# A change to a kernel

A Trainium2 kernel in raw Bass. Each change is traced through the code before it is run; then its result is given, and at the end why.

## The inputs

From the reference program:

~~~python
kernel_name = 'mk_adj_resnorm_d2_adj_r2_c6b4b3'
~~~

The reference program's inputs, by name, type and shape:

~~~text
x: float32 [5120, 64]
adj: float32 [5120, 5120]
L0_gnn_W_u: float32 [64, 64]
L0_gnn_diag_u: float32 [2048]
L0_gnn_par_u: float32 [2]
L0_gnn_W_i: float32 [64, 64]
L0_gnn_diag_i: float32 [3072]
L0_gnn_par_i: float32 [2]
L0_gnn_ln_gamma: float32 [64]
L0_gnn_ln_beta: float32 [64]
L1_gnn_weight: float32 [64, 64]
L1_gnn_bias: float32 [64]
~~~

## The kernel

This version passes the check below. Parts that the changes do not touch are left out, as marked.

~~~python
from contextlib import ExitStack
import concourse.bass as bass
from concourse import mybir
F32 = mybir.dt.float32
BF16 = mybir.dt.bfloat16
U8 = mybir.dt.uint8
U16 = mybir.dt.uint16
ALU = mybir.AluOpType
ACT = mybir.ActivationFunctionType
AX = mybir.AxisListType.X
P = 128
N = 5120
D = 64
N_USERS = 2048
MAX_NEIGH = 100
LN_EPS = 1e-5
BLOCKS = N // P
CHUNK = 512
CHUNKS = N // CHUNK
PER_CHUNK = CHUNK // P
UNIT = 5
UNITS = BLOCKS // UNIT
WIDE = UNIT * CHUNK
RING = 4
A_TILES = BLOCKS * CHUNKS // UNIT
RESIDENT = 5
PAIRS = BLOCKS // 2
TURNED = 4
TURNS = WIDE // P // TURNED
HALF = CHUNK // 2
RANKS = 2 * UNIT
UNSCALE = float(2 ** (127 - MAX_NEIGH))
BIG = 128.0
SHIFT = BIG - MAX_NEIGH - 1
FULL = CHUNKS - RESIDENT
LEFT, RIGHT, BOTH = (0, HALF), (HALF, CHUNK), (0, CHUNK)
B_PRODUCTS = (((0, 0, LEFT), (1, 1, LEFT)), ((0, 0, RIGHT), (1, 1, RIGHT)), ((2, 0, LEFT), (3, 1, LEFT)),
              ((2, 0, RIGHT), (3, 1, RIGHT)), ((4, 0, LEFT), (4, 1, RIGHT)))
WIDE_PRODUCTS = ((0, 0, BOTH), (1, 1, BOTH), (2, 0, BOTH), (3, 1, BOTH), (4, 0, LEFT), (4, 1, RIGHT))
EARLY = UNITS // 2
LATE = [(0, 0), (0, 1), (0, 2), (1, 0), (1, 1), (1, 2), (0, 3), (1, 3)] + [
    (jc, g) for jc in range(2, RESIDENT) for g in range(EARLY)]
LATE_0 = RESIDENT * EARLY
AHEAD = 4
COMPLETE = {jc: LATE_0 + max(n for n, (c, _) in enumerate(LATE) if c == jc) for jc in range(RESIDENT)}
TURN_Y_AFTER = {29: 0, 31: 1, 34: 2, 38: 3}
COPY_Y_AFTER = {29: 0, 31: 1, 35: 2, 39: 3}
LAST_STD_AFTER = {33: 0, 35: 1, 37: 2}
LAST_NORM_AFTER = {32: ((0, 0),), 34: ((0, 1), (1, 0)), 36: ((1, 1), (2, 0)), 38: ((2, 1),)}
E_STEPS0 = 2
CONSTS = 14
NORM_STEPS = 20
LAST_STEPS = 8
def adjacency_layers(
    nc, x_rows, x_cols, adj_rows, adj_cols, w_layer0, w_layer1, per_node, rows_rep, pars_rep, out
):
    w_spill = nc.dram_tensor("w_spill", [FULL, UNITS, P, WIDE], U8, kind="Internal").ap()
    ctx = ExitStack()
    with ctx:
        def sb(name, shape, dt):
            return ctx.enter_context(nc.sbuf_tensor(name, shape, dt))
        def sem(name):
            return ctx.enter_context(nc.semaphore(name))
        adj = sb("adj", [P, RING, WIDE], F32)
        halves = sb("halves", [P, 4, WIDE], BF16)
        w_bytes = sb("w_bytes", [P, PAIRS * BLOCKS * P], U8)
        stage = sb("stage", [P, 2, WIDE], U8)
        X = sb("X", [P, BLOCKS, D], F32)
# ... lines 69 to 76 left out
        ident = sb("ident", [P, P], F32)
# ... lines 78 to 89 left out
        w0 = t[0:D, 0:2, :].rearrange("p two d -> p (two d)")
        xwT = halves[:, 0:2, :].rearrange("p s c -> p (s c)").bitcast(F32)
        more_stage = hi_mid[:, 0:PAIRS, :].rearrange("p b d -> p (b d)").bitcast(U8)
        stages = [stage[:, 0, :], stage[:, 1, :], more_stage[:, 0:WIDE], more_stage[:, WIDE:2 * WIDE]]
        e_all = hi_mid[:, :, :].bitcast(F32)
        tT = hi_mid[:, :, :].rearrange("p b d -> p (b d)").bitcast(F32)
        psum = ctx.enter_context(nc.psum_tensor("psum", [P, 8 * CHUNK], F32))
        def bank(b, n=1):
            return psum[:, b * CHUNK:(b + n) * CHUNK]
        H_BANK, TURN_BANK = 5, 6
        def turn_bank(at):
            return 5 + (at % 3 if at < 2 * TURNS - 1 else 1)
        gamma, beta, bias = (reps[:, i, :].unsqueeze(1).to_broadcast([P, PER_CHUNK, D]) for i in range(3))
        xT_in = sem("xT_in")
        inputs_in = sem("inputs_in")
        small_in = sem("small_in")
        adj_in = [sem(f"adj_in{s}") for s in range(RING)]
        consts_made = sem("consts_made")
        xw_made = sem("xw_made")
# ... lines 109 to 111 left out
        e_step = sem("e_step")
        e_staged = sem("e_staged")
        tiles_used = sem("tiles_used")
        tT_copied = sem("tT_copied")
        t_turned = sem("t_turned")
        t_made = sem("t_made")
# ... lines 118 to 121 left out
        masks_made = sem("masks_made")
        ranks_made = sem("ranks_made")
        ranks_out = sem("ranks_out")
        spilled = [sem(f"spilled{i}") for i in range(len(stages))]
# ... lines 126 to 139 left out
        def chunk_rows(j):
            return X[:, bass.ds(j * PER_CHUNK, PER_CHUNK), :]
        def unit_at(k):
            return (k + UNITS // 2) % UNITS
        bytes_v = w_bytes[:, :].rearrange("p (q r) -> p q r", q=PAIRS)
        def resident_bytes(jc, g):
            return bytes_v[:, bass.ds(PER_CHUNK * jc, PER_CHUNK), g * UNIT * P:(g + 1) * UNIT * P]
        def resident_weights(k):
            return halves[:, k % 4, :].bitcast(U16).rearrange("p (q r) -> p q r", q=PER_CHUNK)
        def loaded_bytes(i):
            return lambda k: adj[:, 2 * i + k // 4, :].bitcast(U8)[:, k % 4 * WIDE:(k % 4 + 1) * WIDE]
        def loaded_weights(k):
            return halves[:, k % 4, :].bitcast(U16)
        def weights_of(place, b, c0, c1, resident):
            if resident:
                return halves[:, place, :].rearrange("p (q b c) -> p q b c", q=PER_CHUNK, b=UNIT)[
                    :, c0 // P:c1 // P, b, :]
            return halves[:, place, b * CHUNK + c0:b * CHUNK + c1]
        def loaded_wait(pair, i):
            def waits(eng, k):
                if k % 4 < 2:
                    eng.wait_ge(bytes_in[2 * i + k // 4], 16 * (pair + 1))
            return waits
        @block.sync
        def _(sp):
            for dst, src in ((w0, w_layer0), (xT, x_cols)):
                sp.dma_start(dst, src).then_inc(xT_in, 16)
            for dst, src in ((nodes[:, :], per_node), (pars[:, :], pars_rep), (X[:, :, :], x_rows)):
                sp.dma_start(dst, src).then_inc(inputs_in, 16)
            TILE = P * WIDE
            rows_flat = adj_rows.rearrange("n p c -> (n p c)")
            cols_flat = adj_cols.rearrange("j g p c -> (j g p c)")
            def load_tile(source, at, s):
                sp.dma_start(adj[:, s, :], source[bass.ds(at, TILE)].rearrange("(p c) -> p c", p=P))\
                    .then_inc(adj_in[s], 16)
            for s in range(RING):
                load_tile(rows_flat, s * TILE, s)
            for dst, src in ((reps[:, :, :], rows_rep), (w1[:, :], w_layer1)):
                sp.dma_start(dst, src).then_inc(small_in, 16)
            with sp.Fori(1, A_TILES // RING) as turn:
                at = [sp.snap(turn * (RING * TILE) + s * TILE) for s in range(RING)]
                free = [sp.snap(RING * turn + (s - RING + 1)) for s in range(RING)]
                masked = [sp.snap(2 * turn + (s - 1)) for s in range(2)]
                for s in range(RING):
                    sp.wait_ge(tiles_used, free[s])
                    if s < 2:
                        sp.wait_ge(row_masks, masked[s])
                    load_tile(rows_flat, at[s], s)
            sp.wait_ge(row_masks, 2 * PAIRS)
            for g in range(RING):
                sp.wait_ge(tiles_used, A_TILES + g - RING + 1)
                load_tile(cols_flat, g * TILE, g)
            with sp.Fori(1, CHUNKS * UNITS // RING) as turn:
                at = [sp.snap(turn * (RING * TILE) + s * TILE) for s in range(RING)]
                free = [sp.snap(RING * turn + (A_TILES + s - RING + 1)) for s in range(RING)]
                for s in range(RING):
                    sp.wait_ge(tiles_used, free[s])
                    load_tile(cols_flat, at[s], s)
            sp.wait_ge(tiles_used, A_TILES + CHUNKS * UNITS)
            for spill in spilled:
                sp.wait_ge(spill, 16 * FULL * UNITS // len(stages))
            for n in range(2 * (CHUNKS - RESIDENT)):
                s, g = n % RING, 4 - n % 2 * 4
                if n >= RING:
                    converted = (RESIDENT * UNITS + (n - RING + 1) * 4) // 2
                    sp.wait_ge(w_by_dve, converted)
                    sp.wait_ge(w_by_act, converted)
                sp.dma_start(adj[:, s, :].bitcast(U8).rearrange("p (g c) -> p g c", g=4),
                             w_spill[n // 2, g:g + 4, :, :].rearrange("g p c -> p g c")).then_inc(bytes_in[s], 16)
            parts = ((0, CHUNKS - 2), (CHUNKS - 2, CHUNKS))
            for a, b in parts:
                sp.wait_ge(last_step, LAST_STEPS * b)
                rows = slice(a * PER_CHUNK, b * PER_CHUNK)
                sp.dma_start(out[:, rows, :], X[:, rows, :]).then_inc(stored, 16)
            sp.wait_ge(stored, 16 * len(parts))
        @block.gpsimd
        def _(pool):
# ... lines 217 to 220 left out
            def select(tile, compare, fill):
                nc.gpsimd.affine_select(out=tile[:, :], in_=tile[:, :], compare_op=compare, fill=fill, base=0,
                                        pattern=[[1, P]], channel_multiplier=-1).then_inc(consts_made, 1)
# ... lines 224 to 230 left out
            select(rest_w, ALU.not_equal, -BIG)
            pool.wait_ge(e_step, E_STEPS0 + 3 * (PAIRS // (2 * PER_CHUNK) + 1))
            for i in range(2):
                nc.gpsimd.tensor_copy(e_now[:, i, :], e_all[:, PAIRS * i, :]).then_inc(e_staged, 1)
            pool.wait_ge(e_step, E_STEPS0 + 3 * (CHUNKS // 2))
            with pool.Fori(1, PAIRS) as pair:
# ... lines 237 to 242 left out
        def _(pe):
            pe.wait_ge(xT_in, 16 * 2)
            pe.wait_ge(consts_made, CONSTS)
            for c in range(CHUNKS):
                w = w0[:, D:2 * D] if c < (N - N_USERS) // CHUNK else w0[:, 0:D]
                nc.tensor.matmul(bank(c // 2)[c % 2 * D:c % 2 * D + D, :], w, xT[:, c * CHUNK:(c + 1) * CHUNK],
                                 start=True, stop=True).then_inc(xw_made, 1)
            for k in range(CHUNKS // 2):
                pe.wait_ge(xwT_copied, k + 1)
                if k >= 3:
                    pe.wait_ge(e_step, E_STEPS0 + 3 * (k - 3) + 2)
                for q in range(PER_CHUNK):
                    at = k * CHUNK + q * P
                    last = nc.tensor.transpose(bank(5 + k % 3)[:, q * P:(q + 1) * P], xwT[:, at:at + P], ident[:, :])
                last.then_inc(xw_turned, 1)
            def tile_times_e(pair, s, first, final, turns=()):
                i, half = s // 2, s % 2
                if half == 0:
                    pe.wait_ge(e_staged, 2 * pair + i + 1)
                pe.wait_ge(adj_in[s], 16 * (pair + 1))
                for k in range(UNIT):
                    c = half * UNIT + k
                    low_row = c % 2 * D
                    last = nc.tensor.matmul(
                        bank(c // 2)[low_row:low_row + D, :], e_now[:, i, :], adj[:, s, k * CHUNK:(k + 1) * CHUNK],
                        start=first and i == 0, stop=final and i == 1, skip_group_check=True)
                    if k == UNIT - 1:
                        last.then_inc(tiles_used, 1)
                    if c % 2 and turns:
                        turn_rows(*turns.pop(0))
            def turn_rows(pair, at, first=False):
                half, n = at // TURNS, at % TURNS
                if n == 0:
                    pe.wait_ge(row_counts, 2 * pair + half + 1)
                if not (first and at < 2):
                    pe.wait_ge(row_bytes, 2 * TURNS * pair + at - 1)
                for b in range(TURNED):
                    cols = slice((TURNED * n + b) * P, (TURNED * n + b + 1) * P)
                    to = bank(turn_bank(at))[:, b * P:(b + 1) * P]
                    nc.tensor.matmul(to, halves[:, 2 + half, cols], minus_ident[:, :], start=True, stop=False)
                    last = nc.tensor.matmul(to, halves[:, half, cols], big_ident[:, :], start=False, stop=True)
                last.then_inc(rows_turned, 1)
            def pair_a(pair, first, final):
                before = [] if first else [(pair - 1, TURNS + n) for n in range(TURNS)]
                tile_times_e(pair, 0, first, final, before)
                tile_times_e(pair, 1, first, final, before)
                turns = [(pair, n, first) for n in range(TURNS)]
                tile_times_e(pair, 2, first, final, turns)
                tile_times_e(pair, 3, first, final, turns)
            pair_a(0, True, False)
            with pe.Fori(1, PAIRS - 1) as pair:
                pair_a(pair, False, False)
            pair_a(PAIRS - 1, False, True)
            for n in range(TURNS):
                turn_rows(PAIRS - 1, TURNS + n)
            for k in range(CHUNKS // 2):
                pe.wait_ge(tT_copied, k + 1)
                if k == 0:
                    pe.wait_ge(row_bytes, 2 * TURNS * PAIRS)
                if k >= 3:
                    pe.wait_ge(t_made, 2 * (k - 2))
                for q in range(PER_CHUNK):
                    last = nc.tensor.transpose(bank(5 + k % 3)[:, q * P:(q + 1) * P],
                                               tT[:, k * CHUNK + q * P:k * CHUNK + (q + 1) * P], ident[:, :])
                last.then_inc(t_turned, 1)
            pe.wait_ge(t_made, CHUNKS)
            def turn_h(s, first):
                pe.wait_ge(hT_copied, s + 1)
                if not first:
                    pe.wait_ge(norm_step, (s - 1) * NORM_STEPS + 1)
                for q in range(PER_CHUNK):
                    last = nc.tensor.transpose(bank(TURN_BANK)[:, q * P:(q + 1) * P], hT[:, q * P:(q + 1) * P],
                                               ident[:, :])
                last.then_inc(h_turned, 1)
            def turn_y(jc, first=False):
                pe.wait_ge(yT_copied, jc + 1)
                if not first:
                    pe.wait_ge(last_step, LAST_STEPS * (jc - 1) + 1)
                for q in range(PER_CHUNK):
                    last = nc.tensor.matmul(bank(TURN_BANK)[:, q * D:(q + 1) * D], hT[:, q * P:(q + 1) * P], w1[:, :],
                                            start=True, stop=True)
                last.then_inc(o_made, 1)
            def weights_times_x(g, place, out_bank, first, final, resident):
                for b in range(UNIT):
                    nc.tensor.matmul(out_bank, hi_mid[:, UNIT * g + b, :], weights_of(place, b, 0, CHUNK, resident),
                                     start=first and b == 0, stop=False, skip_group_check=True)
                for b, upper, (c0, c1) in WIDE_PRODUCTS:
                    last = nc.tensor.matmul(out_bank[upper * D:(upper + 1) * D, c0:c1], low[:, UNIT * g + b, :],
                                            weights_of(place, b, c0, c1, resident),
                                            start=False, stop=final and b >= UNIT - 3, skip_group_check=True)
                last.then_inc(w_used, 1)
            def resident_unit(u, jc, g):
                pe.wait_ge(w_by_act if u % 2 else w_by_dve, u // 2 + 1)
                weights_times_x(g, u % 4, bank(jc), g == EARLY, u == COMPLETE[jc], True)
            def adj_times_t(g, products):
                for b, upper, (c0, c1) in products:
                    last = nc.tensor.matmul(
                        bank(H_BANK)[upper * D:(upper + 1) * D, c0:c1], t[:, UNIT * g + b, :],
                        adj[:, g % RING, b * CHUNK + c0:b * CHUNK + c1],
                        start=g == 0 and b < 2 and c0 == 0, stop=g == UNITS - 1 and b >= 2, skip_group_check=True)
                return last
            def chunk_b(s, ranks, first=False, second=False):
                for g in range(UNITS):
                    pe.wait_ge(adj_in[g % RING], 16 * (A_TILES // RING) + 16 * (2 * s + g // RING + 1))
                    if ranks:
                        pe.wait_ge(masks_made, s * UNITS + g + 1)
                    if g == 0 and not first:
                        pe.wait_ge(hT_copied, s)
                    for b in range(UNIT if ranks else 0):
                        for half in range(2):
                            n = 2 * (UNIT * g + b) + half
                            if not (first and n < 2):
                                pe.wait_ge(ranks_out, s * RANKS * UNITS + n - 1)
                            to = bank(half)[:, 0:HALF]
                            if n < 2:
                                nc.tensor.matmul(to, minus_ident[:, :], shift[:, :].to_broadcast([P, HALF]),
                                                 start=True, stop=False, skip_group_check=True)
                            else:
                                g_, b_ = (g, b - 1) if b else (g - 1, UNIT - 1)
                                at = b_ * CHUNK + half * HALF
                                nc.tensor.matmul(to, rest_w[:, :], halves[:, g_ % RING, at:at + HALF],
                                                 start=False, stop=False, skip_group_check=True)
                            at = b * CHUNK + half * HALF
                            nc.tensor.matmul(to, rank_w[:, :], halves[:, g % RING, at:at + HALF], start=False,
                                             stop=True, skip_group_check=True).then_inc(ranks_made, 1)
                        last = adj_times_t(g, B_PRODUCTS[b])
                    if not ranks:
                        last = adj_times_t(g, WIDE_PRODUCTS)
                    last.then_inc(tiles_used, 1)
                    if g == 0 and not first:
                        turn_h(s - 1, second)
                    if not ranks and g % 2:
                        jc, n = s - FULL, g // 2
                        if s == FULL and g == 1:
                            pe.wait_ge(norm_step, (FULL - 1) * NORM_STEPS)
                            pe.wait_ge(ranks_out, FULL * RANKS * UNITS)
                        if s == FULL and n == EARLY - 1:
                            pe.wait_ge(norm_step, FULL * NORM_STEPS)
                        resident_unit(EARLY * jc + n, jc, EARLY + n)
            chunk_b(0, True, first=True)
# ... lines 383 to 396 left out
            def loaded_chunk(jc, parity):
                for k in range(UNITS):
                    if k == 0:
                        pe.wait_ge(yT_copied, jc - 1)
                    pe.wait_ge(w_by_act if k % 2 else w_by_dve, jc * (UNITS // 2) + k // 2 + 1)
                    weights_times_x(unit_at(k), k % 4, bank(parity), k == 0, k == UNITS - 1, False)
                    if k == 1:
                        turn_y(jc - 1)
# ... lines 405 to 410 left out
        def _(act):
            nc.scalar.preload_act_table_set("sqrt_and_others")
            for k in range(CHUNKS // 2):
                act.wait_ge(xw_made, 2 * k + 2)
                nc.scalar.activation(xwT[:, k * CHUNK:(k + 1) * CHUNK], bank(k), ACT.Copy).then_inc(xwT_copied, 1)
            def write_row_bytes(pair, half):
                for n in range(TURNS):
                    at = half * TURNS + n
                    act.wait_ge(rows_turned, 2 * TURNS * pair + at + 1)
                    nc.scalar.activation(w_bytes[:, bass.ds(pair * (BLOCKS * P) + at * CHUNK, CHUNK)],
                                         bank(turn_bank(at)), ACT.Relu).then_inc(row_bytes, 1)
            write_row_bytes(0, 0)
            with act.Fori(1, PAIRS) as pair:
                write_row_bytes(pair - 1, 1)
                write_row_bytes(pair, 0)
            act.wait_ge(tiles_used, A_TILES)
            for k in range(CHUNKS // 2):
                nc.scalar.activation(tT[:, k * CHUNK:(k + 1) * CHUNK], bank(k), ACT.Copy).then_inc(tT_copied, 1)
            write_row_bytes(PAIRS - 1, 1)
            def std(n, steps, of_step, made):
                act.wait_ge(of_step, steps)
                nc.scalar.activation(rstd[:, n, :], sums[:, n, :], ACT.Sqrt, bias=eps[:, :], scale=1.0 / D)\
                    .then_inc(made, 1)
            def convert(u, to, source):
                if u is not None:
                    act.wait_ge(w_used, u - 3)
                nc.scalar.activation(to, source, ACT.Copy, scale=128.0).then_inc(w_by_act, 1)
            def copy_h(s, first=False):
                act.wait_ge(tiles_used, A_TILES + (s + 1) * UNITS)
                if not first:
                    act.wait_ge(h_turned, s)
                nc.scalar.activation(hT[:, :], bank(H_BANK), ACT.Copy).then_inc(hT_copied, 1)
            def chunk_b(s, ranks, first=False, early_0=False):
                for g in range(UNITS):
                    if not ranks and g in (0, 3):
                        jc, n = s - FULL, 1 if g == 0 else 3
                        convert(None if early_0 else EARLY * jc + n, resident_weights(n), resident_bytes(jc, EARLY + n))
                    if ranks:
                        place = g % len(stages)
                        if not (first and g < len(stages)):
                            act.wait_ge(spilled[place], 16 * (s * (UNITS // len(stages)) + g // len(stages)))
                        for n in range(RANKS):
                            at = s * RANKS * UNITS + g * RANKS + n
                            act.wait_ge(ranks_made, at + 1)
                            nc.scalar.activation(stages[place][:, n * HALF:(n + 1) * HALF], bank(n % 2)[:, 0:HALF],
                                                 ACT.Relu).then_inc(ranks_out, 1)
                        act.wait_ge(ranks_out, s * RANKS * UNITS + (g + 1) * RANKS)
                        act.dma_start(w_spill[bass.ds(s, 1), g, :, :].rearrange("a p c -> p (a c)"),
                                      stages[place]).then_inc(spilled[place], 16)
                    if not first and g == 2:
                        std(0, (s - 1) * NORM_STEPS + 5, norm_step, std_made)
                    if not first and g == 4:
                        std(1, (s - 1) * NORM_STEPS + 14, norm_step, std_made)
            act.wait_ge(t_turned, CHUNKS // 2)
            chunk_b(0, True, first=True)
            copy_h(0, first=True)
            with act.Fori(1, FULL) as s:
                chunk_b(s, True)
                copy_h(s)
            act.wait_ge(row_bytes, 2 * TURNS * PAIRS)
            act.wait_ge(ranks_made, FULL * RANKS * UNITS)
            chunk_b(FULL, False, early_0=True)
            copy_h(FULL)
# ... lines 474 to 477 left out
            def copy_y(jc, used, of_bank):
                act.wait_ge(w_used, used)
                if isinstance(jc, int) and jc == 0:
                    act.wait_ge(h_turned, CHUNKS)
                else:
                    act.wait_ge(o_made, jc)
                nc.scalar.activation(hT[:, :], bank(of_bank), ACT.Copy).then_inc(yT_copied, 1)
            def last_std_of(jc):
                std(0, LAST_STEPS * jc + 6, last_step, last_std)
            def late(n):
                jc, g = LATE[n]
                convert(LATE_0 + n, resident_weights(n), resident_bytes(jc, g))
            for n in range(1, AHEAD, 2):
                late(n)
            copy_h(CHUNKS - 1)
            std(0, (CHUNKS - 1) * NORM_STEPS + 5, norm_step, std_made)
            late(AHEAD + 1)
            std(1, (CHUNKS - 1) * NORM_STEPS + 14, norm_step, std_made)
            for n in range(AHEAD + 3, len(LATE), 2):
                late(n)
                u = LATE_0 + n
                if u in COPY_Y_AFTER:
                    jc = COPY_Y_AFTER[u]
                    copy_y(jc, COMPLETE[jc] + 1, jc)
                if u in LAST_STD_AFTER:
                    last_std_of(LAST_STD_AFTER[u])
            def loaded_chunk(jc, bank_before, waits, source, first=False):
                for k in range(1, UNITS, 2):
                    waits(act, k)
                    convert(jc * UNITS + k, loaded_weights(k), source(k))
                    if k == 1:
                        if first:
                            last_std_of(RESIDENT - 2)
                        copy_y(jc - 1, jc * UNITS, bank_before)
                    if k == 5:
                        last_std_of(jc - 1)
            loaded_chunk(RESIDENT, RESIDENT - 1, loaded_wait(0, 0), loaded_bytes(0), first=True)
            with act.Fori(0, (CHUNKS - RESIDENT - 1) // 2) as pair:
                for i in range(2):
# ... lines 517 to 520 left out
        def _(dve):
# ... lines 522 to 525 left out
            items = (N - N_USERS) // P
            nc.vector.tensor_scalar(nodes[:, 0:items], nodes[:, 0:items], par_prod[:, 1:2], None, ALU.mult)\
                .then_inc(e_step, 1)
            nc.vector.tensor_scalar(nodes[:, items:BLOCKS], nodes[:, items:BLOCKS], par_prod[:, 0:1], None, ALU.mult)\
                .then_inc(e_step, 1)
            dve.wait_ge(e_step, E_STEPS0)
            for k in range(CHUNKS // 2):
                dve.wait_ge(xw_turned, k + 1)
                for half in range(2):
                    blocks = slice((2 * k + half) * PER_CHUNK, (2 * k + half + 1) * PER_CHUNK)
                    turned = bank(5 + k % 3).rearrange("p (q h d) -> p q h d", q=PER_CHUNK, h=2)[:, :, half, :]
                    nc.vector.tensor_tensor(e_all[:, blocks, :], turned, nodes[:, blocks].unsqueeze(2).to_broadcast(
                        [P, PER_CHUNK, D]), ALU.mult).then_inc(e_step, 1)
                dve.wait_ge(e_step, E_STEPS0 + 3 * k + 2)
                blocks = slice(2 * k * PER_CHUNK, (2 * k + 2) * PER_CHUNK)
                nc.vector.tensor_tensor(e_all[:, blocks, :], e_all[:, blocks, :], X[:, blocks, :], ALU.add)\
                    .then_inc(e_step, 1)
            def count_rows(pair, first):
                for half in range(2):
                    pe_done = 2 * TURNS * pair + (half - 1) * TURNS
                    dve.wait_ge(adj_in[half], 16 * (pair + 1))
                    if not first:
                        dve.wait_ge(rows_turned, pe_done)
                    nc.vector.tensor_scalar(halves[:, half, :], adj[:, half, :], 0.0, None, ALU.not_equal)\
                        .then_inc(row_masks, 1)
                    dve.wait_ge(row_masks, 2 * pair + half + 1)
                    if half:
                        dve.wait_ge(row_counts, 2 * pair + 1)
                    before = halves[:, 2, WIDE - 1:WIDE] if half else SHIFT
                    nc.vector.tensor_tensor_scan(halves[:, 2 + half, :], halves[:, half, :], halves[:, half, :],
                                                 before, ALU.add, ALU.max).then_inc(row_counts, 1)
            count_rows(0, True)
            with dve.Fori(1, PAIRS) as pair:
                count_rows(pair, False)
            t_v = t[:, :, :].rearrange("p (c q) d -> p c q d", q=PER_CHUNK)
            for k in range(CHUNKS // 2):
                dve.wait_ge(t_turned, k + 1)
                turned = bank(5 + k % 3).rearrange("p (q h d) -> p q h d", q=PER_CHUNK, h=2)
                nc.vector.tensor_copy(t_v[:, 2 * k, :, :], turned[:, :, 0, :]).then_inc(t_made, 1)
                nc.vector.tensor_copy(t_v[:, 2 * k + 1, :, :], turned[:, :, 1, :]).then_inc(t_made, 1)
            a, b_ = (n[:, :, :] for n in norm)
            def wide(v):
                return v.unsqueeze(2).to_broadcast([P, PER_CHUNK, D])
            def norm_part(s, chunk, part):
                base = s * NORM_STEPS
                done = [0, 5, 14, 20][part]
                def step(ins):
                    nonlocal done
                    ins.then_inc(norm_step, 1)
                    done += 1
                    dve.wait_ge(norm_step, base + done)
                if part == 0:
                    dve.wait_ge(h_turned, s + 1)
                    turned = bank(TURN_BANK).rearrange("p (q h d) -> p q h d", q=PER_CHUNK, h=2)
                    step(nc.vector.tensor_reduce(a, turned.rearrange("p q h d -> p q d h"), AX, ALU.add))
                    step(nc.vector.tensor_reduce(sums[:, 0, :], a, AX, ALU.add))
                    step(nc.vector.scalar_tensor_tensor(b_, wide(sums[:, 0, :]), -1.0 / D, a, ALU.mult, ALU.add))
                    step(nc.vector.tensor_tensor(a, b_, b_, ALU.mult))
                    step(nc.vector.tensor_reduce(sums[:, 0, :], a, AX, ALU.add))
                elif part == 1:
                    dve.wait_ge(std_made, 2 * s + 1)
                    step(nc.vector.reciprocal(rstd[:, 0, :], rstd[:, 0, :]))
                    step(nc.vector.tensor_tensor(a, b_, wide(rstd[:, 0, :]), ALU.mult))
                    step(nc.vector.tensor_tensor(a, a, gamma, ALU.mult))
                    step(nc.vector.tensor_tensor(a, a, beta, ALU.add))
                    step(nc.vector.scalar_tensor_tensor(a, chunk_rows(chunk), 2.0, a, ALU.mult, ALU.add))
                    step(nc.vector.tensor_reduce(sums[:, 1, :], a, AX, ALU.add))
                    step(nc.vector.scalar_tensor_tensor(b_, wide(sums[:, 1, :]), -1.0 / D, a, ALU.mult, ALU.add))
                    step(nc.vector.tensor_tensor(a, b_, b_, ALU.mult))
                    step(nc.vector.tensor_reduce(sums[:, 1, :], a, AX, ALU.add))
                else:
                    dve.wait_ge(std_made, 2 * s + 2)
                    blocks = bass.ds(chunk * PER_CHUNK, PER_CHUNK)
                    step(nc.vector.reciprocal(rstd[:, 1, :], rstd[:, 1, :]))
                    step(nc.vector.tensor_tensor(chunk_rows(chunk), b_, wide(rstd[:, 1, :]), ALU.mult))
                    step(nc.vector.tensor_scalar(hi_mid[:, blocks, 0:D], chunk_rows(chunk), UNSCALE, None, ALU.mult))
                    step(nc.vector.scalar_tensor_tensor(a, chunk_rows(chunk), UNSCALE, hi_mid[:, blocks, 0:D],
                                                        ALU.mult, ALU.subtract))
                    step(nc.vector.tensor_copy(hi_mid[:, blocks, D:2 * D], a))
                    step(nc.vector.tensor_tensor(low[:, blocks, :], a, hi_mid[:, blocks, D:2 * D], ALU.subtract))
            def convert(u, to, source):
                if u is not None:
                    dve.wait_ge(w_used, u - 3)
                nc.vector.tensor_scalar(to, source, 128.0, None, ALU.mult).then_inc(w_by_dve, 1)
            def chunk_b(s, ranks, chunk_before, first=False, early_0=False):
                for g in range(UNITS):
                    if not ranks and g in (0, 4):
                        jc = s - FULL
                        convert(None if early_0 else EARLY * jc + g // 2, resident_weights(g // 2),
                                resident_bytes(jc, EARLY + g // 2))
                    if ranks:
                        dve.wait_ge(adj_in[g % RING], 16 * (A_TILES // RING) + 16 * (2 * s + g // RING + 1))
                        if not (first and g < RING):
                            dve.wait_ge(ranks_made, (s * UNITS + g - RING + 1) * RANKS + 2)
                        nc.vector.tensor_scalar(halves[:, g % RING, :], adj[:, g % RING, :], 0.0, None,
                                                ALU.not_equal).then_inc(masks_made, 1)
                    if not first and g in (2, 4, 6):
                        norm_part(s - 1, chunk_before, g // 2 - 1)
            dve.wait_ge(rows_turned, 2 * TURNS * PAIRS)
            dve.wait_ge(small_in, 16 * 2)
            chunk_b(0, True, None, first=True)
            with dve.Fori(1, FULL) as s:
                chunk_b(s, True, s + (RESIDENT - 1))
            dve.wait_ge(row_bytes, 2 * TURNS * PAIRS)
            dve.wait_ge(ranks_made, FULL * RANKS * UNITS)
            chunk_b(FULL, False, CHUNKS - 1, early_0=True)
            for spill in spilled:
                dve.wait_ge(spill, 16 * FULL * UNITS // len(stages))
            with dve.Fori(FULL + 1, CHUNKS) as s:
                chunk_b(s, False, s - (FULL + 1))
            def last_norm(jc, part):
                done = [0, 6][part]
                def step(ins):
                    nonlocal done
                    ins.then_inc(last_step, 1)
                    done += 1
                    dve.wait_ge(last_step, LAST_STEPS * jc + done)
                if part == 0:
                    dve.wait_ge(o_made, jc + 1)
                    step(nc.vector.tensor_tensor(a, bank(TURN_BANK)[:, 0:PER_CHUNK * D].rearrange(
                        "p (q d) -> p q d", d=D), bias, ALU.add))
                    step(nc.vector.tensor_tensor(a, a, chunk_rows(jc), ALU.add))
                    step(nc.vector.tensor_reduce(sums[:, 0, :], a, AX, ALU.add))
                    step(nc.vector.scalar_tensor_tensor(b_, wide(sums[:, 0, :]), -1.0 / D, a, ALU.mult, ALU.add))
                    step(nc.vector.tensor_tensor(a, b_, b_, ALU.mult))
                    step(nc.vector.tensor_reduce(sums[:, 0, :], a, AX, ALU.add))
                else:
                    dve.wait_ge(last_std, jc + 1)
                    step(nc.vector.reciprocal(rstd[:, 0, :], rstd[:, 0, :]))
                    step(nc.vector.tensor_tensor(chunk_rows(jc), b_, wide(rstd[:, 0, :]), ALU.mult))
            def late(n):
                jc, g = LATE[n]
                convert(LATE_0 + n, resident_weights(n), resident_bytes(jc, g))
            for n in range(0, AHEAD, 2):
                late(n)
            norm_part(CHUNKS - 1, RESIDENT - 1, 0)
            norm_part(CHUNKS - 1, RESIDENT - 1, 1)
            late(AHEAD)
            norm_part(CHUNKS - 1, RESIDENT - 1, 2)
            for n in range(AHEAD + 2, len(LATE), 2):
                late(n)
                for jc, part in LAST_NORM_AFTER.get(LATE_0 + n, ()):
                    last_norm(jc, part)
            def loaded_chunk(jc, waits, source, first=False):
                for k in range(0, UNITS, 2):
                    waits(dve, k)
                    convert(jc * UNITS + k, loaded_weights(k), source(k))
                    if first and k < 4:
                        last_norm(RESIDENT - 2, k // 2)
                    if k >= 4:
                        last_norm(jc - 1, k // 2 - 2)
            loaded_chunk(RESIDENT, loaded_wait(0, 0), loaded_bytes(0), first=True)
            with dve.Fori(0, (CHUNKS - RESIDENT - 1) // 2) as pair:
                for i in range(2):
# ... lines 680 to 682 left out
_INS = ["x_rows", "x_cols", "adj_rows", "adj_cols", "w_layer0", "w_layer1", "per_node", "rows_rep", "pars_rep"]
def kernel(x, adj, L0_gnn_W_u, L0_gnn_diag_u, L0_gnn_par_u, L0_gnn_W_i, L0_gnn_diag_i, L0_gnn_par_i,
# ... lines 685 to 688 left out
    x, adj = np.asarray(x), np.asarray(adj)
    weight = np.asarray(L1_gnn_weight)
    x, adj = x[::-1], adj[::-1, ::-1]
# ... lines 692 to 709 left out
    args = [nc.dram_tensor(n, arrays[n].shape, F32, kind="ExternalInput").ap() for n in _INS]
    out = nc.dram_tensor("out_rows", (P, BLOCKS, D), F32, kind="ExternalOutput").ap()
# ... lines 712 to 715 left out
~~~

## The check

Each version is built for the chip and then run in the instruction-level simulator with its race detector on. The run must end, and the outputs must be finite and agree with the reference within bounds. A version can fail by a data race, a semaphore race, a deadlock, NaN or inf, wrong values, a read of memory that it has not written, or a refusal by the build. The simulator fills memory that was never written with NaN and refuses most reads of bytes that still belong to an earlier tile.

## Change 1, to the kernel above

~~~diff
--- before.py
+++ after.py
@@ -41,7 +41,6 @@
 LATE = [(0, 0), (0, 1), (0, 2), (1, 0), (1, 1), (1, 2), (0, 3), (1, 3)] + [
     (jc, g) for jc in range(2, RESIDENT) for g in range(EARLY)]
 LATE_0 = RESIDENT * EARLY
-AHEAD = 4
 COMPLETE = {jc: LATE_0 + max(n for n, (c, _) in enumerate(LATE) if c == jc) for jc in range(RESIDENT)}
 TURN_Y_AFTER = {29: 0, 31: 1, 34: 2, 38: 3}
 COPY_Y_AFTER = {29: 0, 31: 1, 35: 2, 39: 3}
@@ -54,7 +53,7 @@
 def adjacency_layers(
     nc, x_rows, x_cols, adj_rows, adj_cols, w_layer0, w_layer1, per_node, rows_rep, pars_rep, out
 ):
-    w_spill = nc.dram_tensor("w_spill", [FULL, UNITS, P, WIDE], U8, kind="Internal").ap()
+    w_spill = nc.dram_tensor("w_spill", [FULL, UNITS, P, WIDE // 4], F32, kind="Internal").ap()
     ctx = ExitStack()
     with ctx:
         def sb(name, shape, dt):
@@ -97,6 +96,7 @@
         def bank(b, n=1):
             return psum[:, b * CHUNK:(b + n) * CHUNK]
         H_BANK, TURN_BANK = 5, 6
+        T_BANKS = (5, 6, 7, 2, 3)
         def turn_bank(at):
             return 5 + (at % 3 if at < 2 * TURNS - 1 else 1)
         gamma, beta, bias = (reps[:, i, :].unsqueeze(1).to_broadcast([P, PER_CHUNK, D]) for i in range(3))
@@ -189,12 +189,25 @@
             for g in range(RING):
                 sp.wait_ge(tiles_used, A_TILES + g - RING + 1)
                 load_tile(cols_flat, g * TILE, g)
-            with sp.Fori(1, CHUNKS * UNITS // RING) as turn:
+            spill_flat = w_spill.rearrange("j g p c -> (j g p c)")
+            def column_turn(turn, spill):
                 at = [sp.snap(turn * (RING * TILE) + s * TILE) for s in range(RING)]
                 free = [sp.snap(RING * turn + (A_TILES + s - RING + 1)) for s in range(RING)]
+                if spill:
+                    written = [sp.snap(turn * (RING * RANKS) + (s - RING + 1) * RANKS) for s in range(RING)]
+                    to = [sp.snap((turn - 1) * (TILE // 4 * RING) + TILE // 4 * s) for s in range(RING)]
                 for s in range(RING):
                     sp.wait_ge(tiles_used, free[s])
                     load_tile(cols_flat, at[s], s)
+                    if spill:
+                        sp.wait_ge(ranks_out, written[s])
+                        sp.dma_start(spill_flat[bass.ds(to[s], TILE // 4)].rearrange("(p c) -> p c", p=P),
+                                     stages[s].bitcast(F32))\
+                            .then_inc(spilled[s], 16)
+            with sp.Fori(1, FULL * UNITS // RING + 1) as turn:
+                column_turn(turn, True)
+            with sp.Fori(FULL * UNITS // RING + 1, CHUNKS * UNITS // RING) as turn:
+                column_turn(turn, False)
             sp.wait_ge(tiles_used, A_TILES + CHUNKS * UNITS)
             for spill in spilled:
                 sp.wait_ge(spill, 16 * FULL * UNITS // len(stages))
@@ -204,7 +217,7 @@
                     converted = (RESIDENT * UNITS + (n - RING + 1) * 4) // 2
                     sp.wait_ge(w_by_dve, converted)
                     sp.wait_ge(w_by_act, converted)
-                sp.dma_start(adj[:, s, :].bitcast(U8).rearrange("p (g c) -> p g c", g=4),
+                sp.dma_start(adj[:, s, :].rearrange("p (g c) -> p g c", g=4),
                              w_spill[n // 2, g:g + 4, :, :].rearrange("g p c -> p g c")).then_inc(bytes_in[s], 16)
             parts = ((0, CHUNKS - 2), (CHUNKS - 2, CHUNKS))
             for a, b in parts:
@@ -253,9 +266,9 @@
                     pe.wait_ge(e_step, E_STEPS0 + 3 * (k - 3) + 2)
                 for q in range(PER_CHUNK):
                     at = k * CHUNK + q * P
-                    last = nc.tensor.transpose(bank(5 + k % 3)[:, q * P:(q + 1) * P], xwT[:, at:at + P], ident[:, :])
+                    last = nc.tensor.transpose(bank(T_BANKS[k])[:, q * P:(q + 1) * P], xwT[:, at:at + P], ident[:, :])
                 last.then_inc(xw_turned, 1)
-            def tile_times_e(pair, s, first, final, turns=()):
+            def tile_times_e(pair, s, first, final, turns, at_once=1):
                 i, half = s // 2, s % 2
                 if half == 0:
                     pe.wait_ge(e_staged, 2 * pair + i + 1)
@@ -268,8 +281,10 @@
                         start=first and i == 0, stop=final and i == 1, skip_group_check=True)
                     if k == UNIT - 1:
                         last.then_inc(tiles_used, 1)
-                    if c % 2 and turns:
-                        turn_rows(*turns.pop(0))
+                    if c % 2:
+                        for turn in turns[:at_once]:
+                            turn_rows(*turn)
+                        del turns[:at_once]
             def turn_rows(pair, at, first=False):
                 half, n = at // TURNS, at % TURNS
                 if n == 0:
@@ -287,25 +302,22 @@
                 tile_times_e(pair, 0, first, final, before)
                 tile_times_e(pair, 1, first, final, before)
                 turns = [(pair, n, first) for n in range(TURNS)]
-                tile_times_e(pair, 2, first, final, turns)
-                tile_times_e(pair, 3, first, final, turns)
+                if final:
+                    turns += [(pair, TURNS + n) for n in range(TURNS)]
+                tile_times_e(pair, 2, first, final, turns, 2 if final else 1)
+                tile_times_e(pair, 3, first, final, turns, 3 if final else 1)
             pair_a(0, True, False)
             with pe.Fori(1, PAIRS - 1) as pair:
                 pair_a(pair, False, False)
             pair_a(PAIRS - 1, False, True)
-            for n in range(TURNS):
-                turn_rows(PAIRS - 1, TURNS + n)
             for k in range(CHUNKS // 2):
                 pe.wait_ge(tT_copied, k + 1)
                 if k == 0:
                     pe.wait_ge(row_bytes, 2 * TURNS * PAIRS)
-                if k >= 3:
-                    pe.wait_ge(t_made, 2 * (k - 2))
                 for q in range(PER_CHUNK):
-                    last = nc.tensor.transpose(bank(5 + k % 3)[:, q * P:(q + 1) * P],
+                    last = nc.tensor.transpose(bank(T_BANKS[k])[:, q * P:(q + 1) * P],
                                                tT[:, k * CHUNK + q * P:k * CHUNK + (q + 1) * P], ident[:, :])
                 last.then_inc(t_turned, 1)
-            pe.wait_ge(t_made, CHUNKS)
             def turn_h(s, first):
                 pe.wait_ge(hT_copied, s + 1)
                 if not first:
@@ -348,6 +360,8 @@
                         pe.wait_ge(masks_made, s * UNITS + g + 1)
                     if g == 0 and not first:
                         pe.wait_ge(hT_copied, s)
+                    if first:
+                        pe.wait_ge(t_made, (UNIT * g + UNIT - 1) // PER_CHUNK + 1)
                     for b in range(UNIT if ranks else 0):
                         for half in range(2):
                             n = 2 * (UNIT * g + b) + half
@@ -423,10 +437,10 @@
             with act.Fori(1, PAIRS) as pair:
                 write_row_bytes(pair - 1, 1)
                 write_row_bytes(pair, 0)
+            write_row_bytes(PAIRS - 1, 1)
             act.wait_ge(tiles_used, A_TILES)
             for k in range(CHUNKS // 2):
                 nc.scalar.activation(tT[:, k * CHUNK:(k + 1) * CHUNK], bank(k), ACT.Copy).then_inc(tT_copied, 1)
-            write_row_bytes(PAIRS - 1, 1)
             def std(n, steps, of_step, made):
                 act.wait_ge(of_step, steps)
                 nc.scalar.activation(rstd[:, n, :], sums[:, n, :], ACT.Sqrt, bias=eps[:, :], scale=1.0 / D)\
@@ -454,9 +468,6 @@
                             act.wait_ge(ranks_made, at + 1)
                             nc.scalar.activation(stages[place][:, n * HALF:(n + 1) * HALF], bank(n % 2)[:, 0:HALF],
                                                  ACT.Relu).then_inc(ranks_out, 1)
-                        act.wait_ge(ranks_out, s * RANKS * UNITS + (g + 1) * RANKS)
-                        act.dma_start(w_spill[bass.ds(s, 1), g, :, :].rearrange("a p c -> p (a c)"),
-                                      stages[place]).then_inc(spilled[place], 16)
                     if not first and g == 2:
                         std(0, (s - 1) * NORM_STEPS + 5, norm_step, std_made)
                     if not first and g == 4:
@@ -487,13 +498,13 @@
             def late(n):
                 jc, g = LATE[n]
                 convert(LATE_0 + n, resident_weights(n), resident_bytes(jc, g))
-            for n in range(1, AHEAD, 2):
-                late(n)
+            late(1)
             copy_h(CHUNKS - 1)
+            late(3)
             std(0, (CHUNKS - 1) * NORM_STEPS + 5, norm_step, std_made)
-            late(AHEAD + 1)
+            late(5)
             std(1, (CHUNKS - 1) * NORM_STEPS + 14, norm_step, std_made)
-            for n in range(AHEAD + 3, len(LATE), 2):
+            for n in range(7, len(LATE), 2):
                 late(n)
                 u = LATE_0 + n
                 if u in COPY_Y_AFTER:
@@ -533,7 +544,7 @@
                 dve.wait_ge(xw_turned, k + 1)
                 for half in range(2):
                     blocks = slice((2 * k + half) * PER_CHUNK, (2 * k + half + 1) * PER_CHUNK)
-                    turned = bank(5 + k % 3).rearrange("p (q h d) -> p q h d", q=PER_CHUNK, h=2)[:, :, half, :]
+                    turned = bank(T_BANKS[k]).rearrange("p (q h d) -> p q h d", q=PER_CHUNK, h=2)[:, :, half, :]
                     nc.vector.tensor_tensor(e_all[:, blocks, :], turned, nodes[:, blocks].unsqueeze(2).to_broadcast(
                         [P, PER_CHUNK, D]), ALU.mult).then_inc(e_step, 1)
                 dve.wait_ge(e_step, E_STEPS0 + 3 * k + 2)
@@ -557,12 +568,6 @@
             count_rows(0, True)
             with dve.Fori(1, PAIRS) as pair:
                 count_rows(pair, False)
-            t_v = t[:, :, :].rearrange("p (c q) d -> p c q d", q=PER_CHUNK)
-            for k in range(CHUNKS // 2):
-                dve.wait_ge(t_turned, k + 1)
-                turned = bank(5 + k % 3).rearrange("p (q h d) -> p q h d", q=PER_CHUNK, h=2)
-                nc.vector.tensor_copy(t_v[:, 2 * k, :, :], turned[:, :, 0, :]).then_inc(t_made, 1)
-                nc.vector.tensor_copy(t_v[:, 2 * k + 1, :, :], turned[:, :, 1, :]).then_inc(t_made, 1)
             a, b_ = (n[:, :, :] for n in norm)
             def wide(v):
                 return v.unsqueeze(2).to_broadcast([P, PER_CHUNK, D])
@@ -607,6 +612,12 @@
                 if u is not None:
                     dve.wait_ge(w_used, u - 3)
                 nc.vector.tensor_scalar(to, source, 128.0, None, ALU.mult).then_inc(w_by_dve, 1)
+            def mask_columns(s, g):
+                dve.wait_ge(adj_in[g % RING], 16 * (A_TILES // RING) + 16 * (2 * s + g // RING + 1))
+                if not (isinstance(s, int) and g < RING):
+                    dve.wait_ge(ranks_made, (s * UNITS + g - RING + 1) * RANKS + 2)
+                nc.vector.tensor_scalar(halves[:, g % RING, :], adj[:, g % RING, :], 0.0, None,
+                                        ALU.not_equal).then_inc(masks_made, 1)
             def chunk_b(s, ranks, chunk_before, first=False, early_0=False):
                 for g in range(UNITS):
                     if not ranks and g in (0, 4):
@@ -614,14 +625,18 @@
                         convert(None if early_0 else EARLY * jc + g // 2, resident_weights(g // 2),
                                 resident_bytes(jc, EARLY + g // 2))
                     if ranks:
-                        dve.wait_ge(adj_in[g % RING], 16 * (A_TILES // RING) + 16 * (2 * s + g // RING + 1))
-                        if not (first and g < RING):
-                            dve.wait_ge(ranks_made, (s * UNITS + g - RING + 1) * RANKS + 2)
-                        nc.vector.tensor_scalar(halves[:, g % RING, :], adj[:, g % RING, :], 0.0, None,
-                                                ALU.not_equal).then_inc(masks_made, 1)
+                        if not (first and g == 0):
+                            mask_columns(s, g)
                     if not first and g in (2, 4, 6):
                         norm_part(s - 1, chunk_before, g // 2 - 1)
             dve.wait_ge(rows_turned, 2 * TURNS * PAIRS)
+            mask_columns(0, 0)
+            t_v = t[:, :, :].rearrange("p (c q) d -> p c q d", q=PER_CHUNK)
+            for k in range(CHUNKS // 2):
+                dve.wait_ge(t_turned, k + 1)
+                turned = bank(T_BANKS[k]).rearrange("p (q h d) -> p q h d", q=PER_CHUNK, h=2)
+                nc.vector.tensor_copy(t_v[:, 2 * k, :, :], turned[:, :, 0, :]).then_inc(t_made, 1)
+                nc.vector.tensor_copy(t_v[:, 2 * k + 1, :, :], turned[:, :, 1, :]).then_inc(t_made, 1)
             dve.wait_ge(small_in, 16 * 2)
             chunk_b(0, True, None, first=True)
             with dve.Fori(1, FULL) as s:
@@ -656,13 +671,13 @@
             def late(n):
                 jc, g = LATE[n]
                 convert(LATE_0 + n, resident_weights(n), resident_bytes(jc, g))
-            for n in range(0, AHEAD, 2):
-                late(n)
+            late(0)
+            late(2)
             norm_part(CHUNKS - 1, RESIDENT - 1, 0)
+            late(4)
             norm_part(CHUNKS - 1, RESIDENT - 1, 1)
-            late(AHEAD)
             norm_part(CHUNKS - 1, RESIDENT - 1, 2)
-            for n in range(AHEAD + 2, len(LATE), 2):
+            for n in range(6, len(LATE), 2):
                 late(n)
                 for jc, part in LAST_NORM_AFTER.get(LATE_0 + n, ()):
                     last_norm(jc, part)
~~~

### Trace

1. Hunks in order.
 - Constants: `AHEAD` goes; `w_spill` becomes F32 `[5, 8, 128, 640]`.
 - `T_BANKS = (5, 6, 7, 2, 3)` is new.
 - SP: the column loop is split; the spill DMAs move there (`ranks_out`, `spilled`, `stages`, `w_spill`). The reload of `adj` becomes F32.
 - PE: xw turns go to `T_BANKS[k]`; `turns` gets `at_once`; the last pair turns all ten groups inside `pair_a`; t turns go to `T_BANKS[k]`; the two `t_made` waits go, one per `g` is added in `chunk_b`.
 - ACT: `write_row_bytes(PAIRS - 1, 1)` moves ahead of the tT copies; the spill DMA and its wait go; `late` is reordered.
 - DVE: both turn readers use `T_BANKS[k]`; `mask_columns` is factored out, tile 0 masked before the t copies; `late` is reordered.

2. Spill arithmetic. Constants: BLOCKS 40, UNITS 8, FULL 5, RING 4, RANKS 10, A_TILES 80, TURNS 5, TILE 327680. The spill loop runs turns 1..10, the other 11..19. Turn 1, s=0: `written` = 40 - 30 = 10, which is tile 0 complete; `to` = 0. Turn 5, s=2: `written` = 200 - 10 = 190, tile 18; `to` = 18 tiles of 81920 F32. Turn 10, s=3: 400, tile 39, the last. Place `g % 4` equals s because 8 is a multiple of 4. Each `spilled[s]` gets ten increments, 160, which is `16 * FULL * UNITS // len(stages)`. These counts agree.

3. Can the moved spill race with ACT's reuse of the stage? ACT still waits `spilled[place]` at `16 * (s * 2 + g // 4)`, the number of previous spills in that place. The next DMA on that semaphore waits on `ranks_out` that follows this ACT wait, so one DMA per semaphore is in flight, as the Trainium skill's page "DMA: Bandwidth & Descriptors" asks. The removed ACT self-wait is replaced by SP's `ranks_out` wait on a semaphore that the writing instruction increments. Closed.

4. Can SP now deadlock? Its order is load tile i, then spill tile i-4. The spill needs ten ranks of tile i-4, which PE and ACT make from tiles already loaded, and which need `spilled` only for tile i-8, issued earlier. No cycle.

5. Do F32 views of bytes bring NaN? The first neighbour gives 128 - 28 = 100, later ones less, and Relu clips at 0. Top byte at most 0x64, so every F32 pattern is finite. The reload view is `[P, 4, 640]` on both sides, and `loaded_bytes` reads the same 2560-byte pieces. How many registers the SP loop may hold is not stated by the Trainium skill; 16 snaps are held.

6. `at_once` in the final pair. In s=2, c = 1 and 3 are odd: two each, four turns. In s=3, c = 5, 7, 9: three each, the remaining six. All ten are emitted. ACT emits row bytes for pair 19 half 0 then half 1, before waiting for `tiles_used` 80, so PE's `row_bytes` waits are fed. DVE's half 1 count waits only `rows_turned` 190, all from earlier pairs. No cycle there.

7. The t stage. Turn k=3 writes bank 2 after `tT_copied` 4, so ACT's read of bank 2 is over; k=4 writes bank 3 after 5. With five distinct banks, no reuse wait is required among them. H_BANK 5 is written by `adj_times_t` at g=0 after `t_made` >= (0+4)//4+1 = 2, both DVE reads of bank 5. At g=3 the wait is 5, and block 19 is in chunk 4; at g=7 it is 10. The data and the bank are covered. ACT's overwrite of tT through `stages[2]` waits for `t_turned` 5. `mask_columns(0, 0)` writes `halves[:, 0]` after `rows_turned` 200, PE's last read. Closed.

8. The xw stage, with the same bank tuple. Banks 0..4 receive `xw`, ACT copies them to `xwT`, and turn k=3 writes bank 2 after `xwT_copied` 4, turn k=4 bank 3 after 5. Against ACT that is ordered. DVE then reads `bank(T_BANKS[k])`: bank 2 in `e_step` numbers 2+9+1 and 2+9+2, bank 3 in 2+12+1 and 2+12+2. Formerly those reads were in banks 5 and 6.

9. Who writes banks 2 and 3 next? `tile_times_e(0, 0, ...)`: output `bank(c // 2)[low_row:low_row + D, :]`. With s=0, c runs 0..4, and c=4 writes bank 2 partitions 0..63 with `start=first and i == 0` true. With s=1, c=5 writes bank 2 partitions 64..127, c=6 and 7 bank 3. The question is whether PE waits for DVE's k=3 and k=4 reads.

10. PE's waits before c=4: in the turn loop, at k=4, `e_step` >= 2 + 3 + 2 = 7, which is k=1's two reads. Then `e_staged` >= 1 and `adj_in[0]` >= 16. The Pool code issues the first two stagings after `e_step >= E_STEPS0 + 3 * (PAIRS // (2 * PER_CHUNK) + 1)` = 2 + 3*(20//8 + 1) = 11, the end of k=2 only. Pool's wait for 2 + 15 comes after both stagings. So `e_staged` 1 and 2 say nothing about `e_step` 12 to 17.

11. Could another line order them? `adj_in[0]` comes from an SP load with no wait on DVE. `before` is `[]` for the first pair, so no `turn_rows` runs in s=0 or s=1; the first `row_counts` wait, which would follow DVE's e loop, is at s=2. `xw_turned` is PE's own increment and orders DVE after PE, not the reverse. Nothing orders the c=4 matmul after DVE's k=3 reads, nor c=5..7 after the k=3 and k=4 reads.

12. Nature of the conflict. PE writes bank 2 while DVE may read the same bank and quadrants; the skill's PSUM page calls two engines on one bank and quadrant a collision, with no arbitration. If PE gets there first, `e_all` blocks 24..39 take wrong values; if DVE is earlier in time, the pair is still unordered. This is the third consequence of moving k=3 and k=4 out of banks 5 and 6.

13. The `late` reordering: conversions keep their index order on ACT (1, 3, 5, 7...) and on DVE (0, 2, 4, 6...), and `w_used` waits carry their own numbers. The matching PE lines are left out, so a cycle there cannot be tested.

14. Weighing. Spill, t stage, masks and final-pair turns close. The open fault is early, in the first pair: PE's accumulation into banks 2 and 3 against DVE's reads of the turned xw, released by an `e_staged` that covers only k=0..2. Missing ordering holds on every schedule, so the race detector is expected to report it before any value is compared.

Verdict before the run: it fails with a data race (chance of passing: 7 in 100).

### Result

The version failed with a data race.

~~~text
PsumBankConflict: PSUM bank conflict (core 0): PE WRITE(psum) and the earlier DVE READ(psum) both use PSUM bank 2, partitions 0-31, and nothing orders them: the earlier instruction is DVE instruction #14 and engine PE is only synchronized with DVE instructions through #12.
Prior Instruction I-4100 : DVE TensorTensor out=[dt.float32@hi_mid_set+1792:[[2560, 128], [1, 256]]] in=[dt.float32@psum_set+1088:[[4096, 128], [128, 4], [1, 64]], dt.float32@nodes_set+28:[[40, 128], [1, 4], [0, 64]]] op=AluOpType.mult  update:S[e_step]++1
Current Instruction I-375 :  PE Matmult out=[dt.float32@psum_set+1024:[[4096, 64], [1, 512]]] in=[dt.float32@adj_set+2048:[[10240, 128], [1, 512]], dt.float32@e_now_set:[[128, 128], [1, 64]]] start_tensor_calc=True stop_tensor_calc=False tile_size=(128, 64) tile_position=(0, 0)  update:S[tiles_used]++1
~~~

## Trying a fix

Steps 9 to 11 found this fault. `psum_set+1024` is the c=4 matmul in bank 2; `psum_set+1088` with `nodes_set+28` is DVE's k=3, second-half read. PE needs `e_step` 16 before `pair_a(0, True, False)`, which covers the k=4 reads of bank 3 too.

~~~diff
--- before.py
+++ after.py
@@ -307,4 +307,5 @@
                 tile_times_e(pair, 2, first, final, turns, 2 if final else 1)
                 tile_times_e(pair, 3, first, final, turns, 3 if final else 1)
+            pe.wait_ge(e_step, E_STEPS0 + 3 * (CHUNKS // 2 - 1) + 2)
             pair_a(0, True, False)
             with pe.Fori(1, PAIRS - 1) as pair:
~~~

The wait is for 2 + 12 + 2 = 16, the second read of k=4, so all reads of banks 2 and 3 precede PE's accumulation. PE has already issued every `xw_turned` increment by then, so DVE can reach 16 and no cycle arises. Increment 17 follows DVE's own wait for 16. The remaining risk is a later fault hidden by this one, in the spill, the t stage or the `late` order beside left-out lines. Chance of passing: 89 in 100.

The patched version passed the check.

The run confirms that the patched version builds and passes the race detector and the value comparison; it was not run on a chip. The patch cures the fault but orders more than needed: c=0 to 3 touch only banks 0 and 1, yet they wait too, and c=4 needs only `e_step` 13. That overlap is given up. With five banks, the `e_step` wait at `k >= 3` looks unneeded; no run tested its removal.

## Why change 1 failed

The deciding rule is that two engines on one PSUM bank and quadrant must be ordered. It comes from the message and the Trainium skill's PSUM page. That page gives a collision error and mostly wrong reads on overlap, and a matmul landing first replaces the data, so a result on a chip can be wrong.

Before the change, `bank(5 + k % 3)` kept k=3 and k=4 in banks 5 and 6. PE next wrote those banks in `turn_rows`, after `row_counts` >= 1, which DVE increments after its xw reads.

The trace in hindsight. The forecast was right. Step 10 decided it, with step 9 naming the c=4 matmul.

Step 6 has two false phrases. "c = 5, 7, 9: three each" would make nine; six turns remain, so c=5 and c=7 take three and c=9 none. "waits only `rows_turned` 190" is short: half 1 also waits on `adj_in[1]`, `row_masks` and `row_counts`.

Step 13 rested on left-out PE lines, and step 5 left the register count open. The patched version's pass settles both for the build and the simulator, since the patch leaves those lines alone. The bank 3 conflict of step 11 has the same cause and is covered by the same wait.

To carry over. When a change moves an intermediate into other PSUM banks, find the next access to each new bank and quadrant by an engine other than the reader's, and count which of the reader's increments its waits really cover. A bank tuple safe in one phase needs that count again in every phase that uses it.
